# A change to a kernel

A Trainium2 kernel in Tile for eight cores. Each change is traced through the code before it is run; then its result is given, and at the end why.

## The inputs

From the reference program:

~~~python
kernel_name = 'mk_decoder_preln_d1_seqx_r8_b0f0e4'
~~~

The reference program's inputs, by name, type and shape, before any split over the cores:

~~~text
x: bfloat16 [64, 64, 128]
ctx_1024: bfloat16 [64, 64, 128]
L0_attn_Wv: bfloat16 [128, 128]
L0_attn_bv: bfloat16 [128]
L0_attn_Wo: bfloat16 [128, 128]
L0_attn_bo: bfloat16 [128]
L0_ffn_router_w: bfloat16 [7, 128]
L0_ffn_routing_bias: bfloat16 [7]
L0_ffn_sw1: bfloat16 [352, 128]
L0_ffn_sw2: bfloat16 [128, 352]
L0_ffn_sw3: bfloat16 [352, 128]
L0_ffn_ew1: bfloat16 [7, 352, 128]
L0_ffn_ew2: bfloat16 [7, 128, 352]
L0_ffn_ew3: bfloat16 [7, 352, 128]
~~~

## The kernel

This version passes the check below.

~~~python
import concourse.bass as bass
import concourse.tile as tile
from concourse import mybir
from concourse.libnrt import PhysicalAddress
from concourse.libnrt import get_dma_mask_from_physical, logical_to_physical_core_id
F32 = mybir.dt.float32
BF16 = mybir.dt.bfloat16
I32 = mybir.dt.int32
F16 = mybir.dt.float16
ACT = mybir.ActivationFunctionType
ALU = mybir.AluOpType
AX = mybir.AxisListType
ENG = mybir.EngineType
CORES = ("core_a", "core_b", "hbm")
def input_shard_spec():
    return {"x": (CORES, None, None), "ctx_1024": (CORES, None, None)}
def kernel(tc, ins, outs):
    nc = tc.nc
    with tc.sbuf_pool(name="sb", bufs=1) as sb, tc.sbuf_pool(name="fb", bufs=1) as fb, tc.psum_pool(name="ps", bufs=5) as psp, tc.psum_pool(name="pl", bufs=3) as plp, \
            nc.allow_non_contiguous_dma(reason="small weights"), nc.allow_low_precision(reason="bf16 data"):
        body(tc, nc, ins, outs, sb, fb, psp, plp)
def body(tc, nc, ins, outs, sb, fb, psp, plp):
    out = outs[0]
    I = 352
    NF = 8
    def ps(dt=F32):
        n = 512 if dt == F32 else 1024
        return psp.tile([128, n], dt, name="ps", tag="ps")
    def pl():
        return plp.tile([128, 512], F32, name="pl", tag="pl")
    xn = sb.tile([128, 4, 128], BF16, name="xn")
    x_v = ins["x"].rearrange("(c m x) q d -> c (x q) m d", c=2, m=2)
    nc.sync.dma_start(out=xn[:, 0:2, :], in_=x_v[0])
    nc.scalar.dma_start(out=xn[:, 2:4, :], in_=x_v[1])
    nc.scalar.preload_act_table_set("natural_log_exp_and_others")
    wvT = sb.tile([128, 128], BF16, name="wvT")
    nc.sync.dma_start_transpose(out=wvT[:], in_=ins["L0_attn_Wv"][:, :])
    woT = sb.tile([128, 128], BF16, name="woT")
    nc.sync.dma_start_transpose(out=woT[:], in_=ins["L0_attn_Wo"][:, :])
    ctxT = sb.tile([128, 512], BF16, name="ctxT")
    nc.sync.dma_start_transpose(out=ctxT[:], in_=ins["ctx_1024"].rearrange("b q d -> (b q) d"))
    ident = sb.tile([128, 128], BF16, name="ident")
    nc.vector.memset(ident[:], 1.0)
    mk = sb.tile([128, 4, 4], F32, name="mk")
    nc.vector.memset(mk[:], 1.0)
    nc.gpsimd.affine_select(out=ident[:], in_=ident[:], pattern=[[-1, 128]], base=0, channel_multiplier=1,
                            compare_op=ALU.is_equal, fill=0.0)
    nc.gpsimd.affine_select(out=mk[:], in_=mk[:], pattern=[[-32, 4], [-8, 4]], base=0, channel_multiplier=1,
                            compare_op=ALU.is_ge, fill=0.0)
    nc.gpsimd.affine_select(out=mk[:], in_=mk[:], pattern=[[32, 4], [8, 4]], base=7, channel_multiplier=-1,
                            compare_op=ALU.is_ge, fill=0.0)
    ones = sb.tile([1, 128], BF16, name="ones")
    nc.vector.memset(ones[:], 1.0)
    eps = sb.tile([128, 1], F32, name="eps")
    nc.vector.memset(eps[:], 1e-5)
    vbd = [sb.tile([128, 4, 16, 2, 9], BF16, name="vbd%d" % a) for a in range(2)]
    for a in range(2):
        nc.vector.memset(vbd[a][:], 0.0)
        for b2 in range(2):
            nc.vector.memset(vbd[a][64 * b2:64 * b2 + 64, :, :, b2, 8:9], 1.0)
    mask = sb.tile([128, 4], F32, name="mask")
    nc.vector.tensor_reduce(out=mask[:], in_=mk[:].rearrange("p g j -> p j g"), axis=AX.X, op=ALU.add)
    bv = sb.tile([128, 1], BF16, name="bv")
    nc.gpsimd.dma_start(out=bv[:], in_=ins["L0_attn_bv"].rearrange("(p o) -> p o", o=1))
    bvr = sb.tile([1, 128], BF16, name="bvr")
    nc.gpsimd.dma_start(out=bvr[:], in_=ins["L0_attn_bv"].rearrange("(o p) -> o p", o=1))
    xr = sb.tile([128, 2, 2, 128], BF16, name="xr")
    for c in range(2):
        for gh in range(2):
            for gp in range(2):
                q0 = 32 * gh + 16 * gp
                nc.gpsimd.dma_start(out=xr[64 * gp:64 * gp + 64, c, gh, :], in_=ins["x"][4 * c:4 * c + 4, q0:q0 + 16, :])
    wo_s = nc.dram_tensor("wo_s", [8, 16, 128], BF16)
    nc.gpsimd.dma_start(out=wo_s.rearrange("d l e -> l d e"), in_=woT[:])
    bo = sb.tile([128, 128], BF16, name="bo")
    nc.gpsimd.dma_start(out=bo[:], in_=ins["L0_attn_bo"].rearrange("(o p) -> o p", o=1).broadcast_to([128, 128]))
    cs = sb.tile([128, 4, 128], BF16, name="cs")
    c_v = ins["ctx_1024"].rearrange("(c m x) q d -> c m q x d", c=2, m=2)
    for c in range(2):
        for m in range(2):
            nc.gpsimd.dma_start(out=cs[64 * m:64 * m + 64, 2 * c:2 * c + 2, :], in_=c_v[c, m])
    wor = sb.tile([128, 16, 128], BF16, name="wor")
    nc.gpsimd.dma_start(out=wor[:].rearrange("p l e -> p (l e)"),
                      in_=wo_s.rearrange("d l e -> d (l e)").unsqueeze(0).broadcast_to([16, 8, 2048]))
    rwT = sb.tile([128, 7], BF16, name="rwT")
    nc.gpsimd.dma_start(out=rwT[:], in_=ins["L0_ffn_router_w"].rearrange("e c -> c e"))
    rb = sb.tile([128, 7], BF16, name="rb")
    nc.gpsimd.dma_start(out=rb[:], in_=ins["L0_ffn_routing_bias"].rearrange("(o e) -> o e", o=1).broadcast_to([128, 7]))
    xres = sb.tile([128, 2, 2, 128], F32, name="xres")
    nc.gpsimd.tensor_tensor(out=xres[:], in0=xr[:], in1=bo[:].unsqueeze(1).unsqueeze(1).broadcast_to([128, 2, 2, 128]), op=ALU.add)
    for b2 in range(2):
        s = slice(64 * b2, 64 * b2 + 64)
        nc.gpsimd.tensor_copy(out=vbd[1][s, :, :, b2, 0:8], in_=cs[s].rearrange("p r (h d) -> p r h d", d=8))
    perm = sb.tile([128, 2, 2, 128], BF16, name="perm")
    nc.gpsimd.memset(perm[:], 0.0)
    iv = ident[:].rearrange("p (g m x r) -> p m x g r", g=2, m=2, x=2)
    for gh in range(2):
        for m in range(2):
            nc.gpsimd.tensor_copy(out=perm[:, gh, m].rearrange("p (x h g r) -> p h x g r", x=2, h=2, g=2)[:, gh], in_=iv[:, m])
    CAP = 160
    NS = 7 * CAP
    iota = sb.tile([128, NS], F16, name="iota")
    nc.gpsimd.iota(iota[:], pattern=[[1, NS]], base=0, channel_multiplier=0, allow_small_or_imprecise_dtypes=True)
    pidx = sb.tile([128, 9], F32, name="pidx")
    nc.gpsimd.iota(pidx[:, 0:7], pattern=[[CAP, 7]], base=0, channel_multiplier=1, allow_small_or_imprecise_dtypes=True)
    for e in range(8):
        nc.gpsimd.iota(pidx[32 * (e % 4):32 * (e % 4) + 32, 7 + e // 4:8 + e // 4], pattern=[[0, 1]],
                       base=CAP * e + 128 if e < 7 else -64, channel_multiplier=1, allow_small_or_imprecise_dtypes=True)
    erow = sb.tile([1, 4, 7], BF16, name="erow")
    nc.gpsimd.iota(erow[:], pattern=[[0, 4], [CAP, 7]], base=0, channel_multiplier=0, allow_small_or_imprecise_dtypes=True)
    wrow = sb.tile([128, 7], F32, name="wrow")
    nc.gpsimd.iota(wrow[:], pattern=[[1, 7]], base=0, channel_multiplier=0, allow_small_or_imprecise_dtypes=True)
    nc.gpsimd.tensor_scalar(out=wrow[:], in0=wrow[:], scalar1=-2.0 ** -18, scalar2=None, op0=ALU.mult)
    rev = sb.tile([128, 7], F32, name="rev")
    nc.gpsimd.iota(rev[:], pattern=[[-1, 7]], base=7, channel_multiplier=0, allow_small_or_imprecise_dtypes=True)
    ltri = sb.tile([128, 128], BF16, name="ltri")
    nc.gpsimd.memset(ltri[:], 1.0)
    nc.gpsimd.affine_select(out=ltri[:], in_=ltri[:], pattern=[[1, 128]], base=-1, channel_multiplier=-1, compare_op=ALU.is_ge, fill=0.0)
    onesb = sb.tile([128, 128], BF16, name="onesb")
    nc.gpsimd.memset(onesb[:], 1.0)
    onesh = sb.tile([128, 128], F16, name="onesh")
    nc.gpsimd.memset(onesh[:], 1.0)
    identh = sb.tile([128, 128], F16, name="identh")
    nc.gpsimd.tensor_copy(out=identh[:], in_=ident[:])
    w1T = sb.tile([128, NF * I], BF16, name="w1T")
    w3T = sb.tile([128, NF * I], BF16, name="w3T")
    w2T = sb.tile([128, 3, NF, 128], BF16, name="w2T")
    ew1 = ins["L0_ffn_ew1"].rearrange("e i c -> (e i) c")
    ew3 = ins["L0_ffn_ew3"].rearrange("e i c -> (e i) c")
    ew2 = ins["L0_ffn_ew2"].rearrange("e c i -> (e c) i")
    T = nc.sync.dma_start_transpose
    T(out=w1T[:, 7 * I:], in_=ins["L0_ffn_sw1"][:, :])
    T(out=w3T[:, 7 * I:], in_=ins["L0_ffn_sw3"][:, :])
    T(out=w2T[:, 0:2, 7, :], in_=ins["L0_ffn_sw2"][:, 0:256])
    T(out=w2T[:, 2, 7, :], in_=ins["L0_ffn_sw2"][:, 224:352])
    T(out=w1T[:, :7 * I], in_=ew1)
    T(out=w3T[:, :7 * I], in_=ew3)
    T(out=w2T[:, 0:2, 0:7, :].rearrange("p k e c -> p k (e c)"), in_=ew2[:, 0:256])
    T(out=w2T[:, 2, 0:7, :].rearrange("p e c -> p (e c)"), in_=ew2[:, 224:352])
    def layernorm(xin, nt, tag):
        st = sb.tile([128, nt, 6], F32, name="st" + tag)
        mv = sb.tile([128, nt, 2], F32, name="mv" + tag)
        for i in range(nt):
            nc.vector.bn_stats(out=st[:, i, :], in_=xin[:, i, :])
        for i in range(nt):
            nc.vector.bn_aggr(out=mv[:, i, :], in_=st[:, i, :])
        lg = sb.tile([128, nt], F32, name="lg" + tag)
        rs = sb.tile([128, nt], F32, name="rs" + tag)
        nc.scalar.activation(out=lg[:], in_=mv[:, :, 1], func=ACT.Ln, bias=eps[:])
        nc.scalar.activation(out=rs[:], in_=lg[:], func=ACT.Exp, scale=-0.5)
        xl = sb.tile([128, nt, 128], BF16, name="xl" + tag)
        for i in range(nt):
            nc.vector.tensor_scalar(out=xl[:, i, :], in0=xin[:, i, :], scalar1=mv[:, i, 0:1], scalar2=rs[:, i:i + 1],
                                    op0=ALU.subtract, op1=ALU.mult)
        return xl
    def transposes(xl, nt):
        tp = ps(BF16)
        for i in range(nt):
            nc.tensor.transpose(tp[:, 128 * i:128 * i + 128], xl[:, i, :], ident[:])
        return tp
    rds = sb.tile([128, 4, 16, 2], F32, name="rds")
    def safe_scores(kT, k0, qm, c, tag):
        es = [sb.tile([128, 2, 4, 64], BF16, name="E%s%d%d" % (tag, c, g)) for g in range(4)]
        mx = sb.tile([128, 4, 2], F32, name="mx%s%d" % (tag, c))
        df = sb.tile([128, 4, 2, 64], F32, name="df%s%d" % (tag, c))
        pe = sb.tile([128, 4, 128], BF16, name="pe%s%d" % (tag, c))
        for g in range(4):
            r = slice(32 * g, 32 * g + 32)
            S = ps()
            Sv = S[:].rearrange("p (j m k) -> p j m k", j=4, m=2)
            for j in range(4):
                for m in range(2):
                    for X in range(2):
                        nc.tensor.matmul(Sv[64 * X:64 * X + 64, j, m, :], lhsT=qm[r, j, 2 * m + X, :], rhs=kT[r, k0(m, X):k0(m, X) + 64],
                                         start=True, stop=True)
            nc.vector.tensor_reduce(out=mx[:], in_=Sv, axis=AX.X, op=ALU.max)
            nc.vector.tensor_tensor(out=df[:], in0=Sv, in1=mx[:].unsqueeze(3).broadcast_to([128, 4, 2, 64]), op=ALU.subtract)
            nc.scalar.activation(out=pe[:], in_=df[:].rearrange("p j m k -> p j (m k)"), func=ACT.Exp, scale=8 ** -0.5)
            tp = ps(BF16)
            for j in range(4):
                nc.tensor.transpose(tp[:, 128 * j:128 * j + 128], pe[:, j, :], ident[:])
            for X in range(2):
                nc.vector.tensor_copy(out=es[g][:, X], in_=tp[:, 0:512].rearrange("p (j x q) -> p x j q", j=4, x=2)[:, X])
        return es
    def scores(kT, k0, qm, c, tag):
        S = [ps() for g in range(4)]
        for X in range(2):
            for m in range(2):
                for g in range(4):
                    r = slice(32 * g, 32 * g + 32)
                    nc.tensor.matmul(S[g][64 * m:64 * m + 64, 256 * X:256 * X + 256].rearrange("p (j q) -> p j q", j=4),
                                     lhsT=kT[r, k0(m, X):k0(m, X) + 64],
                                     rhs=qm[r, :, 2 * m + X, :], start=True, stop=True)
        es = []
        for g in range(4):
            e = sb.tile([128, 2, 4, 64], BF16, name="E%s%d%d" % (tag, c, g))
            nc.scalar.activation(out=e[:].rearrange("p a b c -> p (a b c)"), in_=S[g][:], func=ACT.Exp, scale=8 ** -0.5)
            es.append(e)
        return es
    def pv(es, v, c, tag, dt):
        O = ps()
        Ov = O[:, 0:288].rearrange("p (h b d) -> p h b d", h=16, b=2)
        for g in range(4):
            for j in range(4):
                for X in range(2):
                    nc.tensor.matmul(Ov[64 * X:64 * X + 64, 4 * g + j].rearrange("p b d -> p (b d)"), lhsT=es[g][:, X, j, :],
                                     rhs=v[:, 2 * c + X, 4 * g + j].rearrange("p b d -> p (b d)"), start=True, stop=True)
        rd = rds[:, 2 * (tag == "b") + c]
        nc.vector.reciprocal(out=rd, in_=Ov[:, :, :, 8])
        on = sb.tile([128, 2, 128], dt, name="on%s%d" % (tag, c))
        nc.vector.tensor_tensor(out=on[:].rearrange("p b (h d) -> p h b d", d=8), in0=Ov[:, :, :, 0:8],
                                in1=rd.unsqueeze(3).broadcast_to([128, 16, 2, 8]), op=ALU.mult)
        return on
    bvf = sb.tile([128, 1], F32, name="bvf")
    qkv = []
    for c in range(2):
        xl1 = layernorm(xn[:, 2 * c:2 * c + 2, :], 2, "a%d" % c)
        tp = transposes(xl1, 2)
        xlT = sb.tile([128, 256], BF16, name="xlT%d" % c)
        nc.scalar.copy(out=xlT[:], in_=tp[:, 0:256])
        if c == 0:
            nc.vector.tensor_copy(out=bvf[:], in_=bv[:])
        pp = ps()
        nc.tensor.matmul(pp[:, 0:256], lhsT=wvT[:], rhs=xlT[:], start=True, stop=True)
        pT = sb.tile([128, 256], BF16, name="pT%d" % c)
        nc.scalar.activation(out=pT[:], in_=pp[:, 0:256], func=ACT.Identity, bias=bvf[:])
        pm = sb.tile([128, 4, 4, 64], BF16, name="pm%d" % c)
        for j in range(4):
            nc.vector.tensor_scalar(out=pm[:, j].rearrange("p x q -> p (x q)"), in0=pT[:], scalar1=mask[:, j:j + 1], scalar2=None, op0=ALU.mult)
        qkv.append((xlT, pT, pm))
    x1 = [None] * 2
    x2 = [None] * 2
    xl3s = [None] * 2
    xl3T = sb.tile([128, 512], BF16, name="xl3T")
    last_pool = []
    def after(ins, name):
        tc.add_manual_dep(ins, name, mybir.DependencyInfo(mybir.DependencyClass.NoSync, mybir.DependencyReason.DATA), reason="order")
    def layer(c, scores):
        xlT, pT, pm = qkv[c]
        es1 = scores(pT, lambda m, X: 128 * m + 64 * X, pm, c, "a")
        vp = ps()
        for X in range(2):
            o = vp[:, 128 * X:128 * X + 128]
            for m in range(2):
                k0 = 128 * m + 64 * X
                nc.tensor.matmul(o[64 * m:64 * m + 64], lhsT=xlT[:, k0:k0 + 64], rhs=wvT[:], start=True, stop=False)
                nc.tensor.matmul(o[64 * m:64 * m + 64], lhsT=ones[:, 0:64], rhs=bvr[:], start=False, stop=True)
        for m in range(2):
            s = slice(64 * m, 64 * m + 64)
            nc.vector.tensor_copy(out=vbd[0][s, 2 * c:2 * c + 2, :, m, 0:8], in_=vp[s, 0:256].rearrange("p (r h d) -> p r h d", r=2, d=8))
        yield
        on = pv(es1, vbd[0], c, "a", BF16)
        yield
        tps = [transposes(on, 2) for i in range(2)]
        oTs = [sb.tile([128, 10, 4, 4, 4], BF16, name="oTv%d" % c), sb.tile([128, 6, 4, 4, 4], BF16, name="oTs%d" % c)]
        tl = [tp[:, 0:256].rearrange("p (z l) -> p l z", l=16) for tp in tps]
        for y in range(4):
            nc.vector.tensor_tensor(out=oTs[0][:, :, y], in0=tl[0][:, 0:10, 4 * y:4 * y + 4].unsqueeze(2).broadcast_to([128, 10, 4, 4]),
                                    in1=mask[:].unsqueeze(1).unsqueeze(3).broadcast_to([128, 10, 4, 4]), op=ALU.mult)
        for j in range(4):
            nc.scalar.mul(out=oTs[1][:, :, :, j, :], in_=tl[1][:, 10:16].rearrange("p l (y q) -> p l y q", y=4), mul=mask[:, j:j + 1])
        yield
        A = [ps() for g in range(2)]
        for l in range(16):
            for g in range(4):
                r = slice(32 * g, 32 * g + 32)
                p0 = 64 * (g % 2)
                nc.tensor.matmul(A[g // 2][p0:p0 + 64, 0:128], lhsT=oTs[l // 10][r, l % 10].rearrange("p y j q -> p (y j q)"), rhs=wor[r, l, :],
                                 start=l == 0, stop=l == 15)
        x1[c] = sb.tile([128, 2, 128], F32, name="x1%d" % c)
        for gh in range(2):
            nc.vector.tensor_tensor(out=x1[c][:, gh, :], in0=A[gh][:, 0:128], in1=xres[:, c, gh, :], op=ALU.add)
        hl = [sb.tile([128, 2, 128], BF16, name="hl%d%d" % (c, i)) for i in range(2)]
        nc.gpsimd.tensor_copy(out=hl[0][:], in_=x1[c][:])
        last_pool[:] = [nc.gpsimd.tensor_tensor(out=hl[1][:], in0=x1[c][:], in1=hl[0][:], op=ALU.subtract)]
        yield
        xl2 = layernorm(x1[c], 2, "b%d" % c)
        yield
        tps = [transposes(xl2, 2) for i in range(2 - c)]
        qm = sb.tile([128, 4, 4, 64], BF16, name="qm%d" % c)
        for j in (0, 2, 1, 3):
            o = qm[:, j].rearrange("p x (h r) -> p h x r", h=4)
            i = tps[(j // 2) * (c == 0)][:, 0:256].rearrange("p (h x r) -> p h x r", h=4, x=4)
            if j > 1 and c == 0:
                nc.scalar.mul(out=o, in_=i, mul=mask[:, j:j + 1])
            else:
                nc.vector.tensor_scalar(out=o, in0=i, scalar1=mask[:, j:j + 1], scalar2=None, op0=ALU.mult)
        es2 = (scores(ctxT, lambda m, X: 64 * (4 * c + 2 * m + X), qm, c, "b"))
        yield
        xp = pl()
        for m in range(2):
            for i in range(4):
                nc.tensor.matmul(xp[:, 128 * m:128 * m + 128], lhsT=perm[:, i % 2, m, :], rhs=hl[i // 2][:, i % 2, :], start=i == 0, stop=i == 3)
        yield
        on = pv(es2, vbd[1], c, "b", F32)
        x2[c] = sb.tile([128, 2, 128], F32, name="x2%d" % c)
        nc.vector.tensor_tensor(out=x2[c][:], in0=xp[:, 0:256].rearrange("p (m d) -> p m d", m=2), in1=on[:], op=ALU.add)
        yield
        xl3 = layernorm(x2[c], 2, "c%d" % c)
        xl3s[c] = xl3
        tp = transposes(xl3, 2)
        nc.vector.tensor_copy(out=xl3T[:, 256 * c:256 * c + 256], in_=tp[:, 0:256])
    pmax = sb.tile([128, 4], F32, name="pmax")
    oh = sb.tile([128, 4, 7], BF16, name="oh")
    def router():
        lg = sb.tile([128, 4, 7], F32, name="lgt")
        pr_ = sb.tile([128, 4, 7], F32, name="probs")
        eq = sb.tile([128, 4, 7], F32, name="eq")
        fst = sb.tile([128, 4], F32, name="fst")
        lp = ps()
        for i in range(4):
            nc.tensor.matmul(lp[:, 7 * i:7 * i + 7], lhsT=xl3T[:, 128 * i:128 * i + 128], rhs=rwT[:], start=True, stop=True)
        nc.vector.tensor_tensor(out=lg[:], in0=lp[:, 0:28].rearrange("p (t e) -> p t e", t=4),
                                in1=rb[:].unsqueeze(1).broadcast_to([128, 4, 7]), op=ALU.add)
        nc.vector.tensor_scalar(out=lg[:], in0=lg[:], scalar1=50.0, scalar2=-50.0, op0=ALU.min, op1=ALU.max)
        nc.scalar.activation(out=pr_[:], in_=lg[:], func=ACT.Tanh, scale=0.5)
        nc.vector.tensor_scalar(out=pr_[:], in0=pr_[:], scalar1=0.5, scalar2=0.5, op0=ALU.mult, op1=ALU.add)
        nc.vector.tensor_reduce(out=pmax[:], in_=pr_[:], axis=AX.X, op=ALU.max)
        nc.vector.tensor_tensor(out=eq[:], in0=pr_[:], in1=pmax[:].unsqueeze(2).broadcast_to([128, 4, 7]), op=ALU.is_equal)
        nc.vector.tensor_tensor(out=eq[:], in0=eq[:], in1=rev[:].unsqueeze(1).broadcast_to([128, 4, 7]), op=ALU.mult)
        nc.vector.tensor_reduce(out=fst[:], in_=eq[:], axis=AX.X, op=ALU.max)
        nc.vector.tensor_tensor(out=oh[:], in0=eq[:], in1=fst[:].unsqueeze(2).broadcast_to([128, 4, 7]), op=ALU.is_equal)
    xg = sb.tile([128, NS], BF16, name="xg")
    slot = sb.tile([128, 4], F32, name="slot")
    zmax = sb.tile([128, 4], F32, name="zmax")
    dg = sb.tile([128, 4, 128], F16, name="dg")
    pms = []
    xgps = []
    cums = []
    ohs = []
    eqs = []
    last_x = []
    cmx = sb.tile([128, 1], F32, name="cmx")
    csm = sb.tile([128, 1], F32, name="csm")
    def dispatch(c):
        lp = ps()
        for i in range(2):
            o = lp[:, 7 * i:7 * i + 7]
            nc.tensor.matmul(o, lhsT=xl3T[:, 256 * c + 128 * i:256 * c + 128 * i + 128], rhs=rwT[:], start=True, stop=False)
            nc.tensor.matmul(o, lhsT=ones[:], rhs=rb[0:1, :], start=False, stop=True)
        z = sb.tile([128, 2, 7], F32, name="z%d" % c)
        nc.vector.tensor_scalar(out=z[:], in0=lp[:, 0:14].rearrange("p (t e) -> p t e", t=2), scalar1=16.6, scalar2=-50.0,
                                op0=ALU.min, op1=ALU.max)
        nc.vector.tensor_tensor(out=z[:], in0=z[:], in1=wrow[:].unsqueeze(1).broadcast_to([128, 2, 7]), op=ALU.add)
        zm = zmax[:, 2 * c:2 * c + 2]
        nc.vector.tensor_reduce(out=zm, in_=z[:], axis=AX.X, op=ALU.max)
        ohc = oh[:, 2 * c:2 * c + 2, :]
        ohs_ = nc.vector.tensor_tensor(out=ohc, in0=z[:], in1=zm.unsqueeze(2).broadcast_to([128, 2, 7]), op=ALU.is_equal)
        ohs.append(ohs_.ins.name)
        cum = ps()
        cv = cum[:, 0:14].rearrange("p (t e) -> p t e", t=2)
        nc.tensor.matmul(cv, lhsT=ones[:], rhs=erow[:, 0:2, :], start=True, stop=False)
        for t in range(2 * c):
            nc.tensor.matmul(cv, lhsT=onesb[:], rhs=oh[:, t:t + 1, :].broadcast_to([128, 2, 7]), start=False, stop=False)
        nc.tensor.matmul(cv[:, 1:2], lhsT=onesb[:], rhs=oh[:, 2 * c:2 * c + 1, :], start=False, stop=False)
        cums.append(nc.tensor.matmul(cv, lhsT=ltri[:], rhs=ohc, start=False, stop=True).ins.name)
        if c == 1:
            for t in range(4):
                nc.tensor.matmul(cum[:, 64:71], lhsT=onesb[:], rhs=oh[:, t, :], start=t == 0, stop=t == 3)
        sl = sb.tile([128, 2, 7], F32, name="sl%d" % c)
        nc.vector.tensor_tensor(out=sl[:], in0=cv, in1=ohc, op=ALU.mult)
        nc.vector.tensor_reduce(out=slot[:, 2 * c:2 * c + 2], in_=sl[:], axis=AX.X, op=ALU.add)
        yield
        for t in (2 * c, 2 * c + 1):
            p_ = sb.tile([128, NS], BF16, name="pm_%d" % t)
            eq_ = nc.vector.tensor_scalar(out=p_[:], in0=iota[:], scalar1=slot[:, t:t + 1], scalar2=None, op0=ALU.is_equal)
            if t:
                after(eq_.ins, ohs[1])
            pms.append(p_)
            eqs.append(eq_.ins.name)
        if c == 1:
            nc.vector.tensor_reduce(out=cmx[:], in_=cum[:, 64:71], axis=AX.X, op=ALU.max)
            nc.vector.tensor_reduce(out=csm[:], in_=cum[:, 64:71], axis=AX.X, op=ALU.add)
        yield
        if c == 0:
            xgps.extend([pl(), pl()])
        for t in (2 * c, 2 * c + 1):
            for i in range(2):
                mm = nc.tensor.matmul(xgps[i][:], lhsT=xl3s[c][:, t % 2, :], rhs=pms[t][:, 512 * i:512 * i + 512], start=t == 0, stop=t == 3)
                if t + i:
                    after(mm.ins, cums[1])
                last_x[:] = [mm.ins.name]
        yield
        for t in (2 * c, 2 * c + 1):
            nc.scalar.mul(out=dg[:, t, :], in_=identh[:], mul=slot[:, t:t + 1])
    chunks = [layer(0, scores), layer(1, scores)]
    routes = [dispatch(0), dispatch(1)]
    for c in (0, 1, 0, 1, 0, 1, 0, 1, 0, 0, 1, 1, 0, 1, 0, 1, 0):
        next(chunks[c], 0)
    next(routes[0])
    gsh = [sb.tile([128, 512], BF16, name="g%d" % k) for k in range(3)]
    hs = {}
    def shared_mm(k, c):
        k0 = 7 * I + (0, 128, 224)[k]
        h = ps()
        cc = slice(256 * c, 256 * c + 256)
        ms = [nc.tensor.matmul(h[:, 0:256], lhsT=w1T[:, k0:k0 + 128], rhs=xl3T[:, cc], start=True, stop=True),
              nc.tensor.matmul(h[:, 256:512], lhsT=w3T[:, k0:k0 + 128], rhs=xl3T[:, cc], start=True, stop=True)]
        hs[k, c] = h
        return ms
    def shared_silu(k, c):
        s = sb.tile([128, 256], BF16, name="s%d%d" % (k, c))
        nc.scalar.activation(out=s[:], in_=hs[k, c][:, 0:256], func=ACT.Silu)
        hs[k, c] = (hs[k, c], s)
    def shared_g(k, c):
        h, s = hs[k, c]
        g = nc.vector.tensor_tensor(out=gsh[k][:, 256 * c:256 * c + 256], in0=s[:], in1=h[:, 256:512], op=ALU.mult)
        if c == 0:
            after(g.ins, eqs[3])
    shared_mm(0, 0)
    shared_mm(1, 0)
    assert next(chunks[1], 0) == 0
    tc.keep_in_program_order(nc.scalar.preload_act_table_set("silu_and_others"))
    next(routes[1])
    next(routes[0])
    next(routes[0])
    shared_silu(0, 0)
    shared_silu(1, 0)
    shared_mm(2, 0)
    shared_silu(2, 0)
    pool_mark = last_pool[0].ins.name
    after(nc.gpsimd.memset(w2T[0:32, 2, :, :], 0.0).ins, pool_mark)
    zero = sb.tile([128, 512], BF16, name="zero")
    nc.gpsimd.memset(zero[:], 0.0)
    next(routes[1])
    next(routes[1])
    nc.scalar.copy(out=xg[:, 0:512], in_=xgps[0][:])
    xgp = ps()
    for t in range(4):
        last_x[:] = [nc.tensor.matmul(xgp[:, 0:NS - 1024], lhsT=xl3s[t // 2][:, t % 2, :], rhs=pms[t][:, 1024:NS], start=t == 0, stop=t == 3).ins.name]
    nc.vector.tensor_copy(out=xg[:, 1024:NS], in_=xgp[:, 0:NS - 1024])
    for g in routes:
        next(g, 0)
    for k in range(3):
        shared_g(k, 0)
    ysb = sb.tile([128, 9, 128], BF16, name="ysb")
    nc.gpsimd.memset(ysb[96:128, 8, :], 0.0)
    yov = pl()
    ges = []
    last_h = []
    def hidden(e):
        h1 = ps()
        h3 = ps()
        for k in range(3):
            k0 = e * I + (0, 128, 224)[k]
            nc.tensor.matmul(h1[:, CAP * k:CAP * k + CAP], lhsT=w1T[:, k0:k0 + 128], rhs=xg[:, CAP * e:CAP * e + CAP], start=True, stop=True)
        for k in range(3):
            k0 = e * I + (0, 128, 224)[k]
            last_h[:] = [nc.tensor.matmul(h3[:, CAP * k:CAP * k + CAP], lhsT=w3T[:, k0:k0 + 128], rhs=xg[:, CAP * e:CAP * e + CAP], start=True, stop=True).ins.name]
        s = sb.tile([128, 3 * CAP], BF16, name="se%d" % e)
        nc.scalar.activation(out=s[:], in_=h1[:, 0:3 * CAP], func=ACT.Silu)
        g = sb.tile([128, 3, CAP], BF16, name="ge%d" % e)
        nc.vector.tensor_tensor(out=g[:].rearrange("p k n -> p (k n)"), in0=s[:], in1=h3[:, 0:3 * CAP], op=ALU.mult)
        ges.append(g)
    def down(e):
        y = ps()
        for k in range(3):
            last_h[:] = [nc.tensor.matmul(y[:, 0:128], lhsT=ges[e][:, k, 0:128], rhs=w2T[:, k, e, :], start=k == 0, stop=k == 2).ins.name]
        nc.scalar.copy(out=ysb[:, e, :], in_=y[:, 0:128])
    def overflow(i, n):
        prev = last_h[0]
        for k in range(3):
            for e in range(4 * i, 4 * i + n):
                o = 32 * (e % 4)
                after(nc.tensor.matmul(yov[o:o + 32, 128 * i:128 * i + 128], lhsT=ges[e][:, k, 128:160], rhs=w2T[:, k, e, :],
                                       start=k == 0, stop=k == 2).ins, prev)
        nc.vector.tensor_copy(out=ysb[0:32 * n, 7 + i, :], in_=yov[0:32 * n, 128 * i:128 * i + 128])
    srow = sb.tile([128, 512], F16, name="srow")
    pmT = sb.tile([128, 9, 512], BF16, name="pmT")
    pc = sb.tile([128, 4], F32, name="pc")
    tw = sb.tile([128, 4], F32, name="tw")
    rtw = sb.tile([128, 4], F32, name="rtw")
    csh = sb.tile([128, 4], F32, name="csh")
    pw = sb.tile([128, 4], F32, name="pw")
    acc = sb.tile([128, 4, 128], F32, name="acc")
    def slot_rows():
        srp = ps()
        nc.tensor.matmul(srp[:], lhsT=onesh[:], rhs=dg[:].rearrange("p t q -> p (t q)"), start=True, stop=True)
        nc.vector.tensor_copy(out=srow[:], in_=srp[:])
    def back(h, eng):
        return eng.tensor_scalar(out=pmT[:, h, :], in0=srow[:], scalar1=pidx[:, h:h + 1], scalar2=None, op0=ALU.is_equal).ins.name
    pfast = sb.tile([128, 4], F32, name="pfast")
    def weights(pmax):
        nc.vector.tensor_scalar(out=pc[:], in0=pmax[:], scalar1=1e-8, scalar2=1.0 - 1e-8, op0=ALU.max, op1=ALU.min)
        nc.vector.tensor_scalar(out=tw[:], in0=pc[:], scalar1=0.5, scalar2=1e-8, op0=ALU.add, op1=ALU.add)
        nc.vector.tensor_scalar(out=tw[:], in0=tw[:], scalar1=0.5, scalar2=2.0, op0=ALU.max, op1=ALU.min)
        nc.vector.reciprocal(out=rtw[:], in_=tw[:])
        nc.vector.tensor_scalar(out=csh[:], in0=rtw[:], scalar1=0.5, scalar2=None, op0=ALU.mult)
        nc.vector.tensor_tensor(out=pw[:], in0=pc[:], in1=rtw[:], op=ALU.mult)
    def sums():
        nc.scalar.activation(out=pfast[:], in_=zmax[:], func=ACT.Tanh, scale=0.5)
        nc.vector.tensor_scalar(out=pfast[:], in0=pfast[:], scalar1=0.5, scalar2=0.5, op0=ALU.mult, op1=ALU.add)
        weights(pfast)
    def shared_down():
        ysh = pl()
        for t in range(4):
            for k in range(3):
                nc.tensor.matmul(ysh[:, 128 * t:128 * t + 128], lhsT=gsh[k][:, 128 * t:128 * t + 128], rhs=w2T[:, k, 7, :],
                                 start=k == 0, stop=k == 2)
        return ysh
    def shared_add(ysh):
        for t in range(4):
            nc.scalar.mul(out=acc[:, t, :], in_=ysh[:, 128 * t:128 * t + 128], mul=csh[:, t:t + 1])
        for c in range(2):
            nc.gpsimd.tensor_tensor(out=acc[:, 2 * c:2 * c + 2, :], in0=acc[:, 2 * c:2 * c + 2, :], in1=x2[c][:], op=ALU.add)
    ok = sb.tile([128, 128], F32, name="ok")
    ok2 = sb.tile([128, 128], F32, name="ok2")
    okm = sb.tile([128, 1], F32, name="okm")
    okb = sb.tile([128, 1], BF16, name="okb")
    bad = sb.tile([1, 1], I32, name="bad")
    def check():
        nc.vector.tensor_scalar(out=csm[:], in0=csm[:], scalar1=512.0, scalar2=None, op0=ALU.is_equal)
        after(nc.vector.tensor_reduce(out=okm[:], in_=ok[:], axis=AX.X, op=ALU.min).ins, eqs[3])
        nc.vector.scalar_tensor_tensor(out=okb[:], in0=cmx[:], scalar=float(CAP), in1=okm[:], op0=ALU.is_le, op1=ALU.mult)
        nc.vector.tensor_tensor(out=okb[:], in0=okb[:], in1=csm[:], op=ALU.mult)
    def check_sum():
        tot = ps()
        after(nc.tensor.matmul(tot[0:1, 0:1], lhsT=okb[:], rhs=onesb[:, 0:1], start=True, stop=True).ins, last_h[0])
        nc.vector.tensor_scalar(out=bad[:], in0=tot[0:1, 0:1], scalar1=-1.0, scalar2=128.0, op0=ALU.mult, op1=ALU.add)
    slot_rows()
    hidden(0)
    nc.scalar.copy(out=xg[:, 512:1024], in_=xgps[1][:])
    yr = pl()
    nc.tensor.matmul(yr[:], lhsT=onesb[:], rhs=zero[:], start=True, stop=False)
    def scatter(h, t, last=False):
        nc.tensor.matmul(yr[:, 128 * t:128 * t + 128], lhsT=pmT[:, h, 128 * t:128 * t + 128], rhs=ysb[:, h, :], start=False, stop=last)
    hidden(1)
    back(7, nc.gpsimd)
    back(8, nc.gpsimd)
    back(6, nc.gpsimd)
    for k in range(3):
        after(shared_mm(k, 1)[0].ins, last_x[0])
        shared_silu(k, 1)
        shared_g(k, 1)
    rv = rds[:].rearrange("p a h m -> p (a h m)")
    nc.gpsimd.tensor_scalar(out=ok[:], in0=rv, scalar1=1e-30, scalar2=None, op0=ALU.is_gt)
    nc.gpsimd.tensor_scalar(out=ok2[:], in0=rv, scalar1=1e30, scalar2=None, op0=ALU.is_lt)
    nc.gpsimd.tensor_tensor(out=ok[:], in0=ok[:], in1=ok2[:], op=ALU.mult)
    down(0)
    ysh = shared_down()
    back(0, nc.vector)
    hidden(2)
    down(1)
    sums()
    shared_add(ysh)
    back(1, nc.vector)
    hidden(3)
    down(2)
    back(2, nc.vector)
    hidden(4)
    down(3)
    overflow(0, 4)
    back(3, nc.vector)
    hidden(5)
    down(4)
    check()
    back(4, nc.vector)
    hidden(6)
    check_sum()
    down(5)
    back(5, nc.vector)
    down(6)
    overflow(1, 3)
    for h in (0, 1, 2, 3, 4, 5, 7):
        for t in range(4):
            scatter(h, t)
    for t in range(4):
        for h in (8, 6):
            scatter(h, t, h == 6 and t == 3)
    mine = [sb.tile([128, 2, 128], BF16, name="mine%d" % c) for c in range(2)]
    flag = nc.values_load(bad[:], min_val=0, max_val=128)
    with tc.If(flag > 0, preferred_fallthrough_block=False):
        sb = fb
        chunks = [layer(c, safe_scores) for c in range(2)]
        for g in chunks:
            for _ in g:
                pass
        wts = sb.tile([128, 8, 4], F32, name="wts")
        router()
        weights(pmax)
        nc.vector.tensor_copy(out=wts[:, 7, :], in_=csh[:])
        nc.vector.tensor_tensor(out=wts[:, 0:7, :].rearrange("p e t -> p t e"), in0=oh[:], in1=pw[:].unsqueeze(2).broadcast_to([128, 4, 7]), op=ALU.mult)
        s = sb.tile([128, 512], BF16, name="s")
        g3 = sb.tile([128, 3, 512], BF16, name="g3")
        for c in range(2):
            nc.vector.tensor_copy(out=acc[:, 2 * c:2 * c + 2, :], in_=x2[c][:])
        for f in range(8):
            for k in range(3):
                k0 = f * I + (0, 128, 224)[k]
                h1 = ps()
                h3 = ps()
                nc.tensor.matmul(h1[:], lhsT=w1T[:, k0:k0 + 128], rhs=xl3T[:], start=True, stop=True)
                nc.tensor.matmul(h3[:], lhsT=w3T[:, k0:k0 + 128], rhs=xl3T[:], start=True, stop=True)
                nc.scalar.activation(out=s[:], in_=h1[:], func=ACT.Silu)
                nc.vector.tensor_tensor(out=g3[:, k, :], in0=s[:], in1=h3[:], op=ALU.mult)
            y = ps()
            for t in range(4):
                for k in range(3):
                    nc.tensor.matmul(y[:, 128 * t:128 * t + 128], lhsT=g3[:, k, 128 * t:128 * t + 128], rhs=w2T[:, k, f, :],
                                     start=k == 0, stop=k == 2)
            for t in range(4):
                nc.vector.scalar_tensor_tensor(out=acc[:, t, :], in0=y[:, 128 * t:128 * t + 128], scalar=wts[:, f, t:t + 1],
                                               in1=acc[:, t, :], op0=ALU.mult, op1=ALU.add)
        nc.vector.memset(pw[:], 0.0)
        nc.vector.memset(yr[:], 0.0)
    for t in range(4):
        nc.vector.scalar_tensor_tensor(out=mine[t // 2][:, t % 2, :], in0=yr[:, 128 * t:128 * t + 128], scalar=pw[:, t:t + 1],
                                       in1=acc[:, t, :], op0=ALU.mult, op1=ALU.add)
    recv = [nc.dram_tensor("recv%d" % c, [8, 256, 128], BF16) for c in range(2)]
    own = out.rearrange("(r c t x) q d -> r c (x q) t d", r=8, c=2, t=2)
    rest = out.rearrange("(r c b) q d -> c r (b q) d", r=8, c=2)
    with tc.collective(replica_groups=[list(range(8))], shared_outs=[recv[0][:, :, :], recv[1][:, :, :]], sems=2) as cc:
        for sig in cc.barrier_signals:
            after(sig, pool_mark)
        for arm in tc.SwitchCoreId([ENG.Pool, ENG.SP, ENG.Activation], n=128):
            rank = arm.logical % 8
            base = arm.logical - rank
            if rank:
                dst = PhysicalAddress.from_phys(logical_to_physical_core_id(base, arm.node_id_4))
                mask_ = get_dma_mask_from_physical(arm.pa.phys, dst.phys)
                for c in range(2):
                    cc.remote_dma(recv[c][rank].rearrange("(t p) d -> p t d", t=2), mine[c][:], remote_sem=cc.sems[c],
                                  pid=dst.pnc, routing_id=dst.rid, dma_engine_mask=mask_)
            else:
                n = 0
                for r in range(1, 8):
                    src = logical_to_physical_core_id(base + r, arm.node_id_4)
                    n += bin(get_dma_mask_from_physical(src, arm.pa.phys)).count("1")
                for c in range(2):
                    (nc.sync, nc.scalar)[c].dma_start(out=own[0, c], in_=mine[c][:])
                cc.wait_entry_barrier(synchronizes=[recv[0][:, :, :], recv[1][:, :, :]])
                for c in range(2):
                    cc.wait_inc(cc.sems[c], n, acquire=[recv[c][:, :, :]])
                    (nc.sync, nc.scalar)[c].dma_start(out=rest[c, 1:8], in_=recv[c][1:8])
~~~

## The check

Each version is built for the chip and then run in the instruction-level simulator with its race detector on. The run must end, and the outputs must be finite and agree with the reference within bounds. A version can fail by a data race, a semaphore race, a deadlock, NaN or inf, wrong values, a read of memory that it has not written, or a refusal by the build. The simulator fills memory that was never written with NaN and refuses most reads of bytes that still belong to an earlier tile. Tile gives a tile its slot at its first write; tiles of one tag take their slots in the order in which the code first writes them, while other ready work may be reordered; a deadlock over slots is found when the kernel is built.

## Change 1, to the kernel above

~~~diff
--- before.py
+++ after.py
@@ -517,14 +517,16 @@
         tot = ps()
         after(nc.tensor.matmul(tot[0:1, 0:1], lhsT=okb[:], rhs=onesb[:, 0:1], start=True, stop=True).ins, last_h[0])
         nc.vector.tensor_scalar(out=bad[:], in0=tot[0:1, 0:1], scalar1=-1.0, scalar2=128.0, op0=ALU.mult, op1=ALU.add)
+    sums()
+    check()
     slot_rows()
     hidden(0)
     nc.scalar.copy(out=xg[:, 512:1024], in_=xgps[1][:])
     yr = pl()
-    nc.tensor.matmul(yr[:], lhsT=onesb[:], rhs=zero[:], start=True, stop=False)
     def scatter(h, t, last=False):
         nc.tensor.matmul(yr[:, 128 * t:128 * t + 128], lhsT=pmT[:, h, 128 * t:128 * t + 128], rhs=ysb[:, h, :], start=False, stop=last)
     hidden(1)
+    after(nc.tensor.matmul(yr[:], lhsT=onesb[:], rhs=zero[:], start=True, stop=False).ins, last_h[0])
     back(7, nc.gpsimd)
     back(8, nc.gpsimd)
     back(6, nc.gpsimd)
@@ -541,7 +543,6 @@
     back(0, nc.vector)
     hidden(2)
     down(1)
-    sums()
     shared_add(ysh)
     back(1, nc.vector)
     hidden(3)
@@ -553,7 +554,6 @@
     back(3, nc.vector)
     hidden(5)
     down(4)
-    check()
     back(4, nc.vector)
     hidden(6)
     check_sum()
~~~

### Trace

1. The diff, hunk by hunk.
   - Hunk 1a adds `sums()` and `check()` before `slot_rows()`. They touch `zmax`, `pfast`, `pc`, `tw`, `rtw`, `csh`, `pw`, then `csm`, `ok`, `okm`, `cmx`, `okb`.
   - Hunk 1b moves the zeroing matmul into `yr` (tag `pl`, one bank) from before `hidden(1)` to after it, with an order edge to `last_h[0]`.
   - Hunk 2 removes `sums()` between `down(1)` and `shared_add(ysh)`.
   - Hunk 3 removes `check()` between `down(4)` and `back(4, nc.vector)`.

2. `sums()` first. It reads `zmax[:]`, all four columns. `nc.vector.tensor_reduce(out=zm, in_=z[:], ...)` writes columns 0:2 for c=0 and 2:4 for c=1, both in the first stage of `dispatch`. `next(routes[0])` and `next(routes[1])` have run by then, so all four columns are written. `pfast` is written by the Tanh before the vector op reads it. `weights(pfast)` then writes `pc`, `tw`, `rtw`, `csh`, `pw` in order. The later readers are `shared_add` (`csh`) and the final combine (`pw`), both further down. This move closes by those writes.

3. The zeroing matmul. Are writers to `yr` still behind the zeroing? The first `scatter` is in the loop after `overflow(1, 3)`, well after `hidden(1)`, so `start=True` still precedes all `start=False` writes to that bank. TensorE matmuls start and complete in program order by the Trainium skill's TensorE page. `zero` is written by `nc.gpsimd.memset(zero[:], 0.0)` earlier.

4. Does the move upset `pl` slots, with `bufs=3`? First writes in code order, up to the fallback: xp for c=0, xp for c=1, `xgps[0]`, `xgps[1]`, `yr`, `ysh`, `yov`. `yov` is obtained early but first written in `overflow(0, 4)`. `yr` is still first written before `shared_down()`, so the order is unchanged. The fourth tile reuses xp0, `yr` reuses xp1, and `ysh` waits for `xgps[0]`, read by the copy to `xg[:, 0:512]`. `yov` waits for `xgps[1]`, read by the copy to `xg[:, 512:1024]` after `hidden(0)`. The edge to `last_h[0]` names the final h3 matmul of `hidden(1)`, which waits on that `xg` and on `ps` slots, not on `yr`. No cycle.

5. `check()`, line by line at its new place. `csm` and `cmx` are written in `dispatch(1)`'s second stage, reached by the second `next(routes[1])` after `zero`. `eqs[3]` exists, since `pms` for t=3 has been traced.

6. Next line: `nc.vector.tensor_reduce(out=okm[:], in_=ok[:], axis=AX.X, op=ALU.min)`. Who has written `ok` by then? The declaration `ok = sb.tile([128, 128], F32, name="ok")` writes nothing. The only writes are `nc.gpsimd.tensor_scalar(out=ok[:], in0=rv, scalar1=1e-30, ...)` and `nc.gpsimd.tensor_tensor(out=ok[:], in0=ok[:], in1=ok2[:], ...)`. Both stand after the `for k in range(3)` loop with `shared_mm(k, 1)`, which is after `hidden(1)` and the three `back` calls.

7. Could dependency tracking turn the order round? Tile derives dependencies from the traced order. The reduce is traced first, so the gpsimd write becomes a write-after-read behind it, not its producer. `after(..., eqs[3])` only orders the reduce behind a Vector instruction. Before the change `check()` came after `down(4)`, behind both writes. Name `ok` has one tile of one buffer in `sb`, and the fallback's `sb = fb` is separate, so no older contents are legitimately available under that name. All 128 × 128 fp32 of `ok` are read unwritten.

8. What follows: `okm` takes the min over unwritten data, `okb` carries it, and `check_sum()` feeds `bad` and the branch flag. These come after the read itself. Removing the later call leaves no second computation of `okm`.

9. Weighing. The early `sums()` and the moved zeroing matmul hold. The read of `ok` before its first write is certain on every schedule, since the tile has no slot or content at that point. Whether the build or the simulator objects, the fault is a read of never-written memory, met before any NaN reaches an output. The forecast is that failure.

Verdict before the run: it reads memory that it has not written, or goes out of bounds (chance of passing: 3 in 100).

### Result

The version read memory that it had not written, or went out of bounds.

~~~text
concourse.bass_interp.WorkerFailure: Worker process crashed during simulation: 1 (exit code 1), 2 (exit code 1), 3 (exit code 1), 4 (exit code 1), 5 (exit code 1), 6 (exit code 1), 7 (exit code 1), 8 (exit code 1)
Worker 1 raised RuntimeError: Attempt to read data for sbuf tensor ok_944 (id: 145) accessed memory that's uninitialized
(The other workers' errors are in this exception's `raised`, and on stderr.)
~~~

## Trying a fix

Step 6 found this fault: the message's `sbuf tensor ok_944` is its tile `ok`, still uninitialized at the early reduce. The repair must supply both Pool writes ahead of `check()`; hoisting the `rv` block does so and keeps the early check.

~~~diff
--- before.py
+++ after.py
@@ -519,4 +519,8 @@
         nc.vector.tensor_scalar(out=bad[:], in0=tot[0:1, 0:1], scalar1=-1.0, scalar2=128.0, op0=ALU.mult, op1=ALU.add)
     sums()
+    rv = rds[:].rearrange("p a h m -> p (a h m)")
+    nc.gpsimd.tensor_scalar(out=ok[:], in0=rv, scalar1=1e-30, scalar2=None, op0=ALU.is_gt)
+    nc.gpsimd.tensor_scalar(out=ok2[:], in0=rv, scalar1=1e30, scalar2=None, op0=ALU.is_lt)
+    nc.gpsimd.tensor_tensor(out=ok[:], in0=ok[:], in1=ok2[:], op=ALU.mult)
     check()
     slot_rows()
@@ -535,8 +539,4 @@
         shared_silu(k, 1)
         shared_g(k, 1)
-    rv = rds[:].rearrange("p a h m -> p (a h m)")
-    nc.gpsimd.tensor_scalar(out=ok[:], in0=rv, scalar1=1e-30, scalar2=None, op0=ALU.is_gt)
-    nc.gpsimd.tensor_scalar(out=ok2[:], in0=rv, scalar1=1e30, scalar2=None, op0=ALU.is_lt)
-    nc.gpsimd.tensor_tensor(out=ok[:], in0=ok[:], in1=ok2[:], op=ALU.mult)
     down(0)
     ysh = shared_down()
~~~

All four `rds` groups are written by the two `pv` calls of each layer before this point, so the moved Pool operations read complete data and the reduce follows both writes of `ok`. No tile or PSUM slot is added. The remaining risk is an ordering fault around the moved zeroing matmul, which the first failure could have hidden; the `pl` order of `yr`, `ysh`, `yov` stays intact, so a pass is expected. Chance of passing: 91 in 100.

The patched version passed the check.

The run confirms that the repair passes with `sums()`, `check()` and the zeroing matmul all at their moved places; it tested none of them alone, and the patched version was not run on a chip. The patch cures the fault: `ok` has its contents before the reduce. No part of the change is given up. The three Pool operations are now traced ahead of `back(7, nc.gpsimd)` instead of behind it.

## Why change 1 failed

The rule comes from the task's check: a version can fail by a read of memory that it has not written. A `sb.tile(...)` declaration writes nothing, and a dependency follows the traced order, so a write traced later cannot feed an earlier read. In the first kernel `check()` came after `down(4)`, behind both writes of `ok`; that position protected it.

By the code a chip would be harmed too: `okm` would be the minimum of leftover bytes, so `bad` and the branch on `flag > 0` would no longer reflect the reciprocals and could skip the fallback or take it needlessly (not run).

The trace in hindsight. The forecast was right, and by the real cause. Steps 6 and 7 decided it, and they hold.

Step 4 has one false statement, that the h3 matmul of `hidden(1)` "waits on that `xg`", meaning the copy to `xg[:, 512:1024]`. With `CAP` 160, `hidden(1)` reads columns 160 to 319, filled by the earlier copy from `xgps[0]`. The slot order and the finding stand. Step 5's "second" holds only if every `next(routes[1])` is counted: of the two calls after `zero`, the first reaches the stage that writes `csm` and `cmx`.

The result settles step 9's doubt: the build accepted the kernel, and the simulator objected. The patched version keeps the early `sums()` and the moved zeroing matmul, so the two pass in simulation there, together with the repaired check.

To carry over. When a helper call is moved earlier, list every tile its body reads and check that all the writes each read needs stand before it in the new code order; here the producers of `ok` stood outside `check()` and stayed behind.
